# A change to a kernel

A Trainium2 kernel in raw Bass. Each change is traced through the code before it is run; then its result is given, and at the end why.

## The inputs

From the reference program:

~~~python
kernel_name = 'mk_gnn_ffn_d1_gnn_r32_6d5f16'
~~~

The reference program's inputs, by name, type and shape:

~~~text
x: float32 [3125, 256]
src: int32 [53125]
dst: int32 [53125]
L0_gnn_W1: float32 [256, 256]
L0_gnn_a1_src: float32 [4, 64]
L0_gnn_a1_dst: float32 [4, 64]
L0_gnn_b1: float32 [256]
L0_gnn_ln_g: float32 [256]
L0_gnn_ln_b: float32 [256]
L0_gnn_W2: float32 [256, 256]
L0_gnn_a2_src: float32 [1, 256]
L0_gnn_a2_dst: float32 [1, 256]
L0_gnn_b2: float32 [256]
L0_ffn_Wr: float32 [256, 8]
L0_ffn_br: float32 [8]
L0_ffn_ln_g: float32 [8, 256]
L0_ffn_ln_b: float32 [8, 256]
L0_ffn_W1: float32 [8, 256, 1024]
L0_ffn_b1: float32 [8, 1024]
L0_ffn_W2: float32 [8, 1024, 256]
L0_ffn_b2: float32 [8, 256]
~~~

## The kernel

This version passes the check below. Parts that the changes do not touch are left out, as marked.

~~~python
import numpy as np
import concourse.bass as bass
from concourse import mybir
from contextlib import ExitStack
P = 128
N, D = 3125, 256
HEADS, CH = 4, 64
E_IN = 53125
LOOPS = 625
EXPERTS, HID = 8, 1024
SLOPE, EPS = 0.2, 1e-5
NT = (N + P - 1) // P
LAST = N - (NT - 1) * P
NPAD = NT * P
ROWS = (E_IN + P - 1) // P
LOOP_ROWS = (LOOPS + P - 1) // P
EMPTY_ROW = ROWS + LOOP_ROWS
PAD_ROWS = EMPTY_ROW + 1
PAD_DST = 9999
WIN = 16
PER_TILE = P // WIN
NW = (N + WIN - 1) // WIN
NO_DST = NW * WIN
VISITS = 3
RUN = 32
KEYS = NT * WIN
SPAN = 3
WCOLS = NT * PER_TILE
W1T = HEADS * (CH + 1)
T1W = W1T + HEADS
W2T = D + 1
T2W = W2T + 1
GENW = W1T
SPREAD = 60.0
ND = 12
DW = ND * PER_TILE
B1 = ((0, 1),) + tuple((t, min(3, ND - t)) for t in range(1, ND, 3))
B2 = tuple((t, min(2, ND - t)) for t in range(0, ND, 2))
Q1, Q2 = len(B1) * NT, len(B2) * NT
PAIR = 5
PW = 2 * WIN
PAIRS = (NW - DW) // 2
EDGE_TILES = range(ND, NT)
GROUP_N, GROUP_V = (DW, PAIRS), (VISITS, PAIR)
GROUP_R = tuple(n * P // RUN for n in GROUP_V)
PER_STEP = 3
SLOTS1 = 3
SLOTS2 = 8
ROW_SLOTS = (3, 4)
W_AT, W_PAIR = SLOTS1 * HEADS * 384, PAIR * P
W2_AT = 3328
MAX_TILES = (2 * N + EXPERTS * (P - 1)) // P + EXPERTS - 1
SLOT_TILES = 96
CHOICE_ROWS = 2 * NPAD
SET = 5
FC = HID // P
XCHUNKS = (0, 6, 12, 18, NT)
BIG = 3.0e38
GCOLS = 424
GBATCH = GCOLS // 4
assert max(GROUP_N) <= P and DW * VISITS <= 512 and PAIR * P <= (PAD_ROWS - ROWS) * P
assert LOOP_ROWS <= ND and (NW - DW) % 2 == 0
assert MAX_TILES + NT + 1 <= SLOT_TILES
def windows_of(t):
    return [t * PER_TILE + i for i in range(PER_TILE) if t * PER_TILE + i < NW]
def visits_of(b):
    t0, k = B1[b]
    return [(w, v) for t in range(t0, t0 + k) for w in windows_of(t) for v in range(VISITS)]
FIRST_VISITS = visits_of(0)
N_FIRST = len(FIRST_VISITS)
VISITS_AT = {}
_u = N_FIRST
for _b in range(1, len(B1)):
    for _n, (_w, _v) in enumerate(visits_of(_b)):
        VISITS_AT.setdefault((_b - 1) * NT + _n // PER_STEP, []).append((_w, _v, _u))
        _u += 1
def last_pair(t):
    return min((t - ND + 1) * PER_TILE // 2, PAIRS) - 1
PAIR1 = [Q1 - 95 + p * 86 // PAIRS for p in range(PAIRS)]
PAIR2 = [3 + p * (Q2 - 15) // PAIRS for p in range(PAIRS)]
def at_step(steps):
    table = {}
    for n, q in enumerate(steps):
        table.setdefault(q, []).append(n)
    return table
PAIR1_AT, PAIR2_AT = at_step(PAIR1), at_step(PAIR2)
USES = [("window", w) for w in windows_of(0)]
for _q in range(Q1):
    USES += [("window", w) for w, v, u in VISITS_AT.get(_q, ()) if v == 0]
    USES += [("pair", p) for p in PAIR1_AT.get(_q, ())]
USE_OF = {_use: _n for _n, _use in enumerate(USES)}
class Group:
    def __init__(self, tiles, dense, end):
        self.tiles, self.dense, self.end = list(tiles), dense, end
def plan1():
    groups = [Group(range(t0, t0 + k), True, NT * (b + 1)) for b, (t0, k) in enumerate(B1)]
    for t in range(ND, NT, 2):
        tl = range(t, min(t + 2, NT))
        groups.append(Group(tl, False, PAIR1[last_pair(tl[-1])] + 8 * (2 - len(tl))))
    for g in groups:
        n = len(g.tiles)
        g.spread = [g.end + 1 + 2 * i for i in range(n)] if g.dense else []
        g.copy = [q + 2 for q in g.spread]
        g.norm = [q + 3 for q in g.spread] if g.dense else [g.end + 3 + i for i in range(n)]
        g.root = g.norm[-1] + 1
        g.refine = g.root + 1
    groups.sort(key=lambda g: g.refine)
    taken = [q for g in groups for q in g.spread]
    last = 0
    for g in groups:
        g.turn = []
        for i in range(len(g.tiles)):
            q = max(last + 2, g.refine + 1)
            while any(a - 2 < q < a + 3 for a in taken):
                q += 1
            g.turn.append(q)
            last = q
    return groups
def plan2():
    groups = [Group(range(t0, t0 + k), True, NT * (j + 1)) for j, (t0, k) in enumerate(B2)]
    groups += [Group([t], False, PAIR2[last_pair(t)] + 2) for t in EDGE_TILES]
    groups.sort(key=lambda g: g.end)
    last = turn = 0
    for g in groups:
        g.copy = []
        for i in range(len(g.tiles)):
            last = max(last + 1, g.end + 1 + 2 * i)
            g.copy.append(last)
        g.norm = [q + 1 for q in g.copy]
        g.root = g.norm[-1] + 1
        g.refine = g.root + 1
        g.turn = []
        for i in range(len(g.tiles)):
            turn = max(turn + 2, g.refine + 3)
            g.turn.append(turn)
    return groups
G1, G2 = plan1(), plan2()
ORDER1 = [t for g in G1 for t in g.tiles]
ORDER2 = [t for g in G2 for t in g.tiles]
E1 = {t: e for e, t in enumerate(ORDER1)}
E2 = {t: e for e, t in enumerate(ORDER2)}
ROOT1 = {id(g): n for n, g in enumerate(sorted(G1, key=lambda g: g.root))}
ROOTS2 = {(id(g), k): 4 + len(G1) + n + 1 for n, (_, g, k) in
          enumerate(sorted(((g.root + 2 * k, g, k) for g in G2 for k in range(2)), key=lambda a: (a[0], a[2], G2.index(a[1]))))}
END1 = max(g.turn[-1] for g in G1) + 8
END2 = max(g.turn[-1] for g in G2) + 8
def tiles_at(groups, what, q, late=0):
    return [(g, i, t) for g in groups for i, t in enumerate(g.tiles) if i < len(what(g)) and what(g)[i] + late == q]
SPREADS_BEFORE, TURNS_BEFORE = {}, {}
_a = _b = 0
for _q in range(END1):
    for _g, _i, _t in tiles_at(G1, lambda g: g.spread, _q):
        SPREADS_BEFORE["spread", _t], TURNS_BEFORE["spread", _t] = _a, _b
        _a += 1
    for _g, _i, _t in tiles_at(G1, lambda g: g.turn, _q):
        SPREADS_BEFORE["turn", _t], TURNS_BEFORE["turn", _t] = _a, _b
        _b += 1
ROWS_AT = {1 + 2 * _k: f"edge{_k}" for _k in range((len(EDGE_TILES) + 3) // 4)}
for _j in range(1, len(B2)):
    ROWS_AT[(_j - 1) * NT + 9] = _j
ROWS_OF, LOGITS_BEFORE, ROWS_BEFORE = {}, {}, {}
_a, _b = B1[0][1] + 1, 0
for _q in range(END2):
    if _q in ROWS_AT:
        ROWS_OF[_q], LOGITS_BEFORE["rows", _q] = _a, _b
        _a += 1
    for _g, _i, _t in tiles_at(G2, lambda g: g.turn, _q, 3):
        ROWS_BEFORE[_t] = _a
        _b += 1
VB2 = [B1[0][1]] + [ROWS_OF[(j - 1) * NT + 9] for j in range(1, len(B2))]
def build(nc, x, src, dst, g_w1, g_a1s, g_a1d, g_b1, g_lng, g_lnb, g_w2, g_a2s, g_a2d, g_b2,
          f_wr, f_br, f_lng, f_lnb, f_w1, f_b1, f_w2, f_b2, out):
    f32, i32, bf16, f16, u16 = (mybir.dt.float32, mybir.dt.int32, mybir.dt.bfloat16, mybir.dt.float16, mybir.dt.uint16)
    ALU, ACT, AX = mybir.AluOpType, mybir.ActivationFunctionType, mybir.AxisListType
    RED = bass.bass_isa.ReduceOp
    ds = bass.ds
    def dram(name, shape, dt=f32):
        return nc.dram_tensor(name, shape, dt, kind="Internal").ap()
    escr = dram("edge_runs", (PAD_ROWS * P, 1), i32)
    v_rows = dram("v_rows", (NT, HEADS, P))
    v_pairs = dram("v_pairs", (len(EDGE_TILES), P // PW, HEADS, PW))
    c_all = dram("counts_all", (2, NT, P, NT, P), u16)
    rows1 = dram("rows_1", (NPAD, T1W))
    rows2 = dram("rows_2", (NPAD, T2W))
    gen = dram("general_sums", (NPAD, GENW))
    xtab = dram("xtab", (NPAD, D))
    ytab = dram("ytab", (CHOICE_ROWS + P, D))
    with ExitStack() as ctx:
        def sb(name, shape, dt=f32):
            return ctx.enter_context(nc.sbuf_tensor(name, shape, dt))
        def sem(name):
            return ctx.enter_context(nc.semaphore(name))
        def sems(name, n):
            return [sem(f"{name}{k}") for k in range(n)]
        slots = sb("slots", [P, NT, T1W])
        h2t = sb("h2t", [P, NT, T2W])
        arena = sb("arena", [P, 12800])
        ring_a = sb("ring_a", [P, W_AT + 2 * W_PAIR])
        spare = sb("spare", [P, 2048])
        vbb = sb("vbb", [P, max(4224, 2560 + PAIR * T1W)])
        ohs = sb("ohs", [P, 4, VISITS, P], bf16)
        ohk = sb("ohk", [P, 8, KEYS], bf16)
        lo_s = sb("lo_s", [P, DW, VISITS], bf16)
        kk_s = sb("kk_s", [P, VISITS, DW])
        XB = sb("XB", [P, 2, 2, W1T])
        XE = sb("XE", [P, 2, 2, W1T])
        orow = sb("orow", [P, 5, D])
        xr = orow[:, 2:4, :]
        xn = sb("xn", [P, 4, D])
        xnT = sb("xnT", [P, 4, 2, P])
        st6 = sb("st6", [P, NT, 6])
        mv = sb("mv", [P, NT, 2])
        rstd = sb("rstd", [P, NT])
        vpe = sb("vpe", [P, NT])
        root = sb("root", [P, NT])
        rs1 = sb("rs1", [P, NT])
        rt2 = sb("rt2", [P, NT])
        tmp_c = sb("tmp_c", [P, NT])
        tmp_b = sb("tmp_b", [P, NT])
        rden = sb("rden", [P, 2, HEADS])
        es1 = sb("es1", [P, NT, HEADS])
        ed1 = sb("ed1", [P, NT, HEADS])
        es2 = h2t[:, :, W2T:W2T + 1]
        ed2 = sb("ed2", [P, NT, 1])
        p1 = sb("p1", [P, NT, HEADS])
        u1 = slots[:, :, W1T:T1W]
        v1 = sb("v1", [P, NT, HEADS])
        p2 = sb("p2", [P, NT, 1])
        pu2 = sb("pu2", [P, NT, 1])
        np2 = sb("np2", [P, NT, 1])
        v2 = sb("v2", [P, NT, 1])
        mm8 = sb("mm8", [P, 2 * HEADS])
        mx8 = sb("mx8", [2 * HEADS, 1])
        M8 = sb("M8", [P, 2 * HEADS])
        nm2 = sb("nm2", [P, 2])
        idx_e = sb("idx_e", [P, PAIRS * PAIR], i32)
        dst_e = sb("dst_e", [P, PAIRS * PAIR])
        hit = sb("hit", [P, PAIR * HEADS * PW])
        pe2 = sb("pe2", [P, 2, 2, PAIR])
        glx = sb("glx", [P, 16], i32)
        w1a = sb("w1a", [P, 2, D + 2 * HEADS])
        w2a = sb("w2a", [P, 2, D + 2])
        wr = sb("wr", [P, 2, EXPERTS])
        b1r = sb("b1r", [P, D])
        b2r = sb("b2r", [P, D])
        brr = sb("brr", [P, EXPERTS])
        vecs = sb("vecs", [P, P])
        cols = sb("cols", [P, 100])
        ident = sb("ident", [P, P])
        ones = sb("ones", [P, P])
        upper = sb("upper", [P, P])
        iota_i = ring_a[:, 0:KEYS].bitcast(i32)
        iota_w = sb("iota_w", [P, WCOLS])
        iota_p = iota_w[:, 0:P]
        iota_b = sb("iota_b", [P, P], bf16)
        iota_k = sb("iota_k", [P, KEYS], f16)
        wbase = sb("wbase", [P, WCOLS])
        part_i = sb("part_i", [P, 1], i32)
        part_f = sb("part_f", [P, 1])
        wb_p = sb("wb_p", [P, 2])
        edges = ring_a[:, 4 * 1024:4 * 1024 + 4 * ROWS]
        d_i, s_i, pk = (edges[:, k * ROWS:(k + 1) * ROWS].bitcast(i32) for k in range(3))
        d_f = edges[:, 3 * ROWS:4 * ROWS]
        pk_pad = sb("pk_pad", [P, 6], i32)
        dn_i = sb("dn_i", [P, 2], i32)
        ends_f = sb("ends_f", [P, 2])
        ends_i = sb("ends_i", [P, 2], i32)
        wfl = sb("wfl", [P, 2])
        wfk = sb("wfk", [P, SPAN])
        thk = sb("thk", [P, SPAN])
        cntk = sb("cntk", [P, SPAN])
        stw = sb("stw", [P, 4])
        r0_i = sb("r0_i", [P, 2], i32)
        r0_f = sb("r0_f", [P, 2])
        rows_i = sb("rows_i", [P, 2, max(GROUP_R)], i32)
        bad = sb("bad", [P, 4])
        fl_f = sb("fl_f", [P, 4])
        flags = sb("flags", [P, 2], i32)
        lg = sb("lg", [P, NT, EXPERTS])
        top = sb("top", [P, 2, NT])
        first = sb("first", [P, NT])
        gate = sb("gate", [P, 2, NT])
        valid = sb("valid", [P, NT])
        iota_m8 = sb("iota_m8", [P, EXPERTS])
        pos = sb("pos", [P, 2, NT])
        pos_i = sb("pos_i", [P, 2, NT], i32)
        pa = sb("pa", [P, 2, NT])
        pb = sb("pb", [P, 2, NT])
        pai = sb("pai", [P, 2, NT], i32)
        pbi = sb("pbi", [P, 2, NT], i32)
        cid = sb("cid", [P, 2, NT])
        cid_i = sb("cid_i", [P, 2, NT], i32)
        nt_i = sb("nt_i", [P, EXPERTS], i32)
        ntf = sb("ntf", [P, EXPERTS])
        ecum = sb("ecum", [P, EXPERTS])
        ebase = sb("ebase", [P, EXPERTS])
        etab = sb("etab", [P, 2, EXPERTS], i32)
        slot_g = sb("slot_g", [P, SLOT_TILES], i32)
        slot_s = vecs[:, 0:SLOT_TILES].bitcast(i32)
        gi = sb("gi", [P, 1], i32)
        si = sb("si", [P, 1], i32)
        arena_u = arena[:, :].bitcast(u16)
        C1 = [arena_u[:, (b % 2) * 9600:(b % 2) * 9600 + NT * k * P].rearrange("p (h n) -> p h n", h=NT) for b, (_, k) in enumerate(B1)]
        C2 = [arena_u[:, a:a + 6400].rearrange("p (t h n) -> p t h n", t=2, h=NT) for a in (9600, 0)]
        GL1 = [a.rearrange("p (k c) -> p k c", k=PAIR) for a in
               (arena[:, 9600:9600 + PAIR * T1W], arena[:, 11000:11000 + PAIR * T1W], vbb[:, 2560:2560 + PAIR * T1W])]
        GL2 = [arena[:, a:a + PAIR * T2W].rearrange("p (k c) -> p k c", k=PAIR) for a in (9600, 11000, 8000, 3200)]
        fw1 = [vbb[:, 2176:4224].rearrange("p (k n) -> p k n", k=2), arena[:, 5248:7296].rearrange("p (k n) -> p k n", k=2)]
        fw2 = [spare[:, :].rearrange("p (f n) -> p f n", f=FC),
               arena[:, 7296:9344].rearrange("p (f n) -> p f n", f=FC)]
        slots_f = slots[:, :, :].rearrange("p t c -> p (t c)")
        h2f = h2t[:, :, :].rearrange("p t c -> p (t c)")
        F, F2 = h2f[:, 600:600 + WCOLS], h2f[:, 800:800 + WCOLS]
        EC0, EC1 = GROUP_V[0] * P, GROUP_V[1] * P
        Gk = [h2f[:, 1000:1000 + EC0].bitcast(i32), h2f[:, 1000 + EC0:1000 + EC0 + EC1].bitcast(i32)]
        EDGE = 1000 + EC0 + EC1
        u_lo, u_hi, u_d = (h2f[:, EDGE + k * EC0:EDGE + (k + 1) * EC0].bitcast(i32) for k in range(3))
        f_lo, f_dl, f_v, f_kk = (h2f[:, EDGE + (3 + k) * EC0:EDGE + (4 + k) * EC0] for k in range(4))
        u_src, u_dst = (h2f[:, EDGE + k * EC1:EDGE + (k + 1) * EC1].bitcast(i32) for k in range(2))
        f_src, f_pdl, f_pv = (h2f[:, EDGE + (2 + k) * EC1:EDGE + (3 + k) * EC1] for k in range(3))
        junk = [arena[:, 8000 + k * ROWS:8000 + (k + 1) * ROWS] for k in range(SPAN + 1)]
        g_dl, g_ok = (arena[:, 8000 + k * GCOLS:8000 + (k + 1) * GCOLS] for k in range(2))
        S1 = [ring_a[:, k * HEADS * 384:(k + 1) * HEADS * 384] for k in range(SLOTS1)]
        S2 = [ring_a[:, k * 256:(k + 1) * 256] for k in range(SLOTS2)]
        W1 = [ring_a[:, W_AT + k * W_PAIR:W_AT + (k + 1) * W_PAIR].rearrange("p (e c) -> p e c", c=P) for k in range(2)]
        W2 = [ring_a[:, W2_AT + k * W_PAIR:W2_AT + (k + 1) * W_PAIR].rearrange("p (e c) -> p e c", c=P) for k in range(P // PW)]
        vb1 = vbb[:, 0:1536].rearrange("p (t h n) -> p t h n", h=HEADS, n=P)
        ve1 = [vbb[:, 1536 + k * 512:1536 + (k + 1) * 512] for k in range(2)]
        vb2 = [vbb[:, k * 256:(k + 1) * 256] for k in range(2)]
        ve2 = vbb[:, 512:512 + len(EDGE_TILES) * P]
        vT = F2[0:NT * HEADS, 0:P]
        Wg = ring_a[:, 0:NT * P].rearrange("p (s n) -> p s n", s=NT)
        OT = spare[:, 0:HEADS * 384].rearrange("p (h n) -> p h n", h=HEADS)
        Ct = spare[:, 0:1600].bitcast(u16).rearrange("p (s n) -> p s n", s=NT)
        gd_f, glo_f, ghi_f, gkk_f = (spare[:, k * GCOLS:(k + 1) * GCOLS] for k in range(4))
        a12 = spare[:, 0:4 * D].rearrange("p (l s c) -> p l s c", l=2, s=2)
        prod = spare[:, 4 * D:8 * D].rearrange("p (k s c) -> p k s c", k=2, s=2)
        ohb = h2f[:, 0:2 * NT * P].rearrange("p (k t n) -> p k t n", k=2, t=NT)
        oha = arena[:, 0:2 * NT * SLOT_TILES].rearrange("p (k t n) -> p k t n", k=2, t=NT)
        hid = ring_a[:, 0:HID].rearrange("p (f n) -> p f n", n=P)
        xg = ring_a[:, HID:HID + D]
        xeT = ring_a[:, HID + D:HID + 2 * D].rearrange("p (k n) -> p k n", k=2)
        ys = ring_a[:, HID + 2 * D:HID + 3 * D]
        yl = [arena[:, i * SET * 2 * D:(i + 1) * SET * 2 * D].rearrange("p (t c) -> p t c", t=SET) for i in range(NT // SET)]
        gb_u = orow[:, 0, 0:KEYS // 2].bitcast(u16).rearrange("p (h d) -> p h d", d=WIN)
        dst_g = [d_i, slots_f[:, 0:ROWS].bitcast(i32)]
        src_g = [s_i, slots_f[:, ROWS:2 * ROWS].bitcast(i32)]
        pk_g = [pk, slots_f[:, 2 * ROWS:3 * ROWS].bitcast(i32)]
        dl_g = [(g_dl, g_ok), (slots_f[:, 3 * ROWS:3 * ROWS + GCOLS], slots_f[:, 5 * ROWS:5 * ROWS + GCOLS])]
        lg2, ohm, cand, inc, pos_e = (ring_a[:, W2_AT + k * 200:W2_AT + (k + 1) * 200].rearrange("p (t e) -> p t e", e=EXPERTS) for k in range(5))
        slot_f, slot_e = (ring_a[:, W2_AT + 1400 + k * SLOT_TILES:W2_AT + 1400 + (k + 1) * SLOT_TILES] for k in range(2))
        oh = ring_a[:, W2_AT + 1000:W2_AT + 1400].rearrange("p (k t e) -> p k t e", k=2, e=EXPERTS)
        fb2 = vbb[:, 0:2 * D].rearrange("p (c n) -> p c n", c=2)
        edB = orow[:, 1, 0:P]
        diag = orow[:, 1, P:2 * P]
        gz = xr[:, 0, 0:NT]
        gl = xr[:, 0, 32:32 + NT]
        gm = xr[:, 0, 64:64 + NT]
        ge = xr[:, 0, 96:96 + NT]
        gmx = xr[:, 0, 128:129]
        gmy = xr[:, 0, 129:130]
        bank = [ctx.enter_context(nc.psum_tensor(f"bank{k}", [P, 512], f32)) for k in range(8)]
        HB = (0, 1, 4, 5)
        KEY_BANKS = ((0, 1), (6, 7))
        s_x = sems("x_loaded", 5)
        s_dst = sem("dst_loaded")
        s_srcl = sem("src_loaded")
        s_dn = sem("dst_next_loaded")
        s_w = sem("graph_weights_loaded")
        s_vec = sem("vectors_loaded")
        s_pool = sem("pool_constants")
        s_zero = sem("tail_zeroed")
        s_dve = sem("dve_chain")
        s_F = sem("window_counts_ready")
        s_st = sem("window_starts_summed")
        s_rows = sem("run_indices_ready")
        s_pk = sem("edges_packed")
        s_scr = sem("edges_written")
        s_rg = sems("edge_runs_gathered", 2)
        s_un = sem("edge_keys_ready")
        s_ut = sem("edge_keys_transposed")
        s_lk = sem("edge_keys_in_sbuf")
        s_gz = sem("general_sums_zeroed")
        s_vecT = sem("vectors_transposed")
        s_xn = sem("xn_ready")
        s_T = sem("tile_transposed")
        s_TS = sem("transposed_tile_in_sbuf")
        s_H = sem("tile_projected")
        s_HS = sem("projection_in_sbuf")
        s_HE = sem("scores_in_sbuf")
        s_var = sem("variances_ready")
        s_root = sem("roots_ready")
        s_m8 = sem("local_extremes")
        s_mT = sem("extremes_transposed")
        s_mx = sem("extremes_reduced")
        s_mb = sem("extremes_spread")
        s_em = sem("exponents_ready")
        s_ex = sem("weights_ready")
        s_fl = sem("flags_ready")
        s_vt = sem("v_table_ready")
        s_oh = sem("edge_onehots_ready")
        s_vis = sem("visits_summed")
        s_cw = sem("window_in_sbuf")
        s_dg = sem("extra_loops_added")
        s_cst = sems("counts_stored", 2)
        s_cld = sems("counts_loaded", 2)
        s_vT = sem("v_transposed")
        s_vTs = sem("v_transposed_in_sbuf")
        s_vd = sem("v_rows_written")
        s_vl = sem("v_rows_loaded")
        s_scl = sem("table_scaled")
        s_vb = sem("v_rows_spread")
        s_vbs = sem("v_rows_in_sbuf")
        s_r = sem("excess_ready")
        s_a = sem("weights_block_ready")
        s_mm = sem("step_summed")
        s_ot = sem("head_sums_in_sbuf")
        s_tr = sem("sums_transposed")
        s_xb = sem("sums_by_node_in_sbuf")
        s_gl = sems("general_sums_loaded", 2)
        s_xl = sems("x_tile_loaded", 2)
        s_ge1 = sems("general_edge_tile_loaded", 2)
        s_gl2 = sems("general_second_sums_loaded", 2)
        s_oe = sem("edge_tile_normalised")
        s_tab = sem("rows_1_stored")
        s_ht = sem("rows_2_stored")
        s_wz = sem("weight_columns_zeroed")
        s_ve = sems("edge_tile_v_rows_loaded", 2)
        s_g = sems("rows_gathered", 4)
        s_pw = sem("pair_weights_ready")
        s_pv = sem("pair_visits_summed")
        s_qd = sem("pair_sums_in_sbuf")
        s_pe = sem("pair_exponents_ready")
        s_on = sem("sums_normalised")
        s_xt = sems("tokens_written", 4)
        s_fw = sems("expert_weights_loaded", 2)
        s_gx = sem("gate_exponent_ready")
        s_ge = sem("gate_exp_done")
        s_ohm = sem("choices_ready")
        s_pre = sem("ranks_ready")
        s_ob = sem("slot_onehot_ready")
        s_ob2 = sem("slot_onehot_weighted")
        s_om = sem("slot_onehot_used")
        s_slot = sem("slots_ready")
        s_fwu = sem("expert_weights_used")
        s_gi = sem("token_indices_ready")
        s_xg = sem("tokens_gathered")
        s_xT = sem("tokens_transposed")
        s_xe = sem("expert_input_ready")
        s_h = sem("hidden_ready")
        s_hg = sem("hidden_activated")
        s_y = sem("expert_output_ready")
        s_ys = sem("expert_output_in_sbuf")
        s_sc = sem("results_scattered")
        s_yl = sems("results_loaded", NT // SET)
        s_o = sem("output_ready")
        s_out = sem("output_stored")
        s_all = sem("all_results_scattered")
        s_mark = sem("steps_marked")
        s_gch = sems("general_build_chain", 2)
        s_ged = sems("general_scores_in_sbuf", 2)
        s_gnode = sems("general_node_chain", 2)
        s_ge_in = sems("general_edges_in_and_counts_out", 2)
        s_go = sems("general_onehots_ready", 2)
        s_gv = sems("general_visits_summed", 2)
        s_gc = sems("general_window_free", 2)
        s_gct = sems("general_counts_in_and_sums_out", 2)
        s_gcr = sems("general_counts_ready", 2)
        s_gdi = sems("general_diag_ready", 2)
        s_geb = sems("general_scores_spread", 2)
        s_gmx = sems("general_max_local", 2)
        s_gma = sems("general_max_global", 2)
        s_gsh = sems("general_shifted", 2)
        s_gex = sems("general_exp_done", 2)
        s_gw = sems("general_weights_ready", 2)
        s_gsm = sems("general_tile_summed", 2)
        s_gxs = sems("general_tile_copied", 2)
        s_gen = sem("general_done")
        class Chain:
            def __init__(self, eng, sem_):
                self.eng, self.sem, self.n, self.i = eng, sem_, 0, None
            def link(self, ins):
                self.n += 1
                ins.then_inc(self.sem, 1)
                at = self.n if self.i is None else self.i * self.per + (self.n - self.first * self.per)
                self.eng.wait_ge(self.sem, at)
            def enter(self, i, first, per):
                self.i, self.first, self.per, self.start = i, first, per, self.n
            def leave(self, passes):
                assert self.n - self.start == self.per, (self.n - self.start, self.per)
                self.n = self.start + self.per * passes
                self.i = None
        def after(eng, sem_, value):
            if value > 0:
                eng.wait_ge(sem_, value)
        def slot_of(n):
            if n < PAIRS:
                k = n % ROW_SLOTS[0]
                return GL1[k], s_g[k], 16 * PAIR * (n // ROW_SLOTS[0] + 1)
            k = (n - PAIRS) % ROW_SLOTS[1]
            before = len(range(k, PAIRS, ROW_SLOTS[0])) if k < ROW_SLOTS[0] else 0
            return GL2[k], s_g[k], 16 * PAIR * (before + (n - PAIRS) // ROW_SLOTS[1] + 1)
        def block_of(t):
            return next(b for b, (t0, k) in enumerate(B1) if t0 <= t < t0 + k)
        def tiles1(b):
            return range(B1[b][0], B1[b][0] + B1[b][1])
        def bank_of(use):
            return bank[4 + USE_OF[use] % 2]
        def spread_of(g):
            return g.spread
        def copy_of(g):
            return g.copy
        def norm_of(g):
            return g.norm
        def turn_of(g):
            return g.turn
        def slice_of(g):
            return slice(g.tiles[0], g.tiles[-1] + 1)
        block = ctx.enter_context(nc.Block())
        @block.sync
        def _(sp):
# ... lines 522 to 540 left out
            def block_rows(b):
                t0, k = B1[b]
                sp.wait_ge(s_r, b * NT)
                sp.dma_start(vb1[:, 0:k, :, :].rearrange("p t h n -> p (t h n)"),
                             v_rows[t0:t0 + k].rearrange("t h n -> (t h n)").unsqueeze(0).partition_broadcast(P)).then_inc(s_vl, 16)
            def edge_tile_rows(t):
                if t - 2 >= ND:
                    sp.wait_ge(s_pw, last_pair(t - 2) + 1)
                sp.dma_start(ve1[t % 2], v_pairs[t - ND].rearrange("w h d -> (w h d)").unsqueeze(0).partition_broadcast(P)).then_inc(s_ve[t % 2], 16)
            def store_counts(b):
                for i, t in enumerate(tiles1(b)):
                    sp.wait_ge(s_cw, (t + 1) * PER_TILE)
                    if t < LOOP_ROWS:
                        sp.wait_ge(s_dg, t + 1)
                    sp.dma_start(c_all[0, t], C1[b][:, :, i * P:(i + 1) * P]).then_inc(s_cst[b % 2], 16)
            def load_counts(j):
                t0, k = B2[j]
                for i in range(k):
                    sp.dma_start(C2[j % 2][:, i, :, :], c_all[0, t0 + i]).then_inc(s_cld[j % 2], 16)
            edge_tile_rows(ND)
            edge_tile_rows(ND + 1)
# ... lines 562 to 567 left out
            for q in range(END1):
# ... lines 569 to 579 left out
                for t in EDGE_TILES:
                    if t >= ND + 2 and q == PAIR1[last_pair(t - 2)]:
                        edge_tile_rows(t)
                if q == (len(B1) - 1) * NT + 3:
# ... lines 584 to 586 left out
                    load_counts(0)
                if q == Q1:
                    sp.wait_ge(s_a, Q1)
                    load_counts(1)
                    sp.dma_start(fw1[0], f_w1[0].rearrange("(k p) n -> p k n", p=P)).then_inc(s_fw[0], 16)
# ... lines 592 to 597 left out
            for q in range(END2):
# ... lines 599 to 604 left out
                if q % NT == 0 and 0 < q // NT < len(B2) - 1:
                    sp.wait_ge(s_a, Q1 + q)
                    load_counts(q // NT + 1)
                if q == Q2:
                    sp.wait_ge(s_a, Q1 + Q2)
                    sp.dma_start(fb2[:, 0, :], f_b2[0:1, :].partition_broadcast(P)).then_inc(s_fw[0], 16)
                    sp.dma_start(fb2[:, 1, :], f_b2[1:2, :].partition_broadcast(P)).then_inc(s_fw[1], 16)
# ... lines 612 to 632 left out
        def _(pool):
# ... lines 634 to 650 left out
            def general_layer(layer, heads):
                with pool.Fori(0, NT) as t:
                    for h in range(heads):
                        with pool.Fori(0, P) as n:
                            at = t * (heads * P) + (h * P + n)
                            pool.wait_ge(s_gmx[layer], at + 1)
                            pool.sem_inc(s_mark, 1)
                            pool.partition_all_reduce(gmy, gmx, P, RED.max).then_inc(s_gma[layer], 1)
            def gather_rows(n, table, width):
                to, s_in, _ = slot_of(n)
                m = n % PAIRS
                before = n - ROW_SLOTS[n // PAIRS] if m >= ROW_SLOTS[n // PAIRS] else -1
                for k in range(PAIR):
                    after(pool, s_pv, before * PAIR + k + 1 if before >= 0 else 0)
                    pool.indirect_dma_start(to[:, k, 0:width], None, table,
                                            bass.IndirectOffsetOnAxis(idx_e[:, m * PAIR + k:m * PAIR + k + 1], 0)).then_inc(s_in, 16)
# ... lines 667 to 673 left out
            pool.wait_ge(s_lk, 2)
            for n in range(PAIRS):
                gather_rows(n, rows1, T1W)
            pool.wait_ge(s_mm, Q1 * HEADS)
            pool.wait_ge(s_pv, PAIRS * PAIR)
            pool.memset(ring_a[:, W2_AT:W2_AT + P // PW * W_PAIR], 0.0).then_inc(s_wz, 1)
            pool.wait_ge(s_ht, 16 * NT)
            for n in range(PAIRS, PAIRS + ROW_SLOTS[1]):
                gather_rows(n, rows2, T2W)
            pool.wait_ge(s_fl, 2)
# ... lines 684 to 686 left out
            pool.wait_ge(s_gen, 2)
            for n in range(PAIRS + ROW_SLOTS[1], 2 * PAIRS):
                gather_rows(n, rows2, T2W)
            for k in range(2):
# ... lines 691 to 698 left out
            def gather_tokens(g):
                pool.wait_ge(s_gi, g + 1)
                pool.sem_inc(s_mark, 1)
                pool.indirect_dma_start(xg, None, xtab, bass.IndirectOffsetOnAxis(gi[:, 0:1], 0)).then_inc(s_xg, 16)
            def scatter_results(n):
                pool.wait_ge(s_ys, n + 1)
                pool.sem_inc(s_mark, 1)
                pool.indirect_dma_start(ytab, bass.IndirectOffsetOnAxis(si[:, 0:1], 0), ys, None).then_inc(s_sc, 16)
# ... lines 707 to 717 left out
        def _(act):
# ... lines 719 to 738 left out
            def root_of(tiles, n):
                act.wait_ge(s_var, n)
                act.activation(root[:, tiles], vpe[:, tiles], ACT.Sqrt).then_inc(s_root, 1)
            def window_out(w):
                t = w // PER_TILE
                b = block_of(t)
                act.wait_ge(s_vis, (w + 1) * VISITS)
                if b >= 2 and w == B1[b][0] * PER_TILE:
                    act.wait_ge(s_a, (b - 1) * NT)
                    act.wait_ge(s_cst[b % 2], 16 * sum(B1[a][1] for a in range(b % 2, b - 1, 2)))
                i, wi = t - B1[b][0], w % PER_TILE
                act.activation(C1[b][:, :, i * P + wi * WIN:i * P + (wi + 1) * WIN],
                               bank_of(("window", w))[:, 0:KEYS].rearrange("p (h d) -> p h d", d=WIN), ACT.Copy).then_inc(s_cw, 1)
            def keys_out(g):
                act.wait_ge(s_ut, g + 1)
                n = GROUP_N[g]
                a, b = (bank[k][:, 0:GROUP_V[g] * n].rearrange("p (v w) -> p w v", w=n) for k in KEY_BANKS[g])
                if g == 0:
                    act.activation(lo_s[:, :, :], a, ACT.Copy)
                    act.activation(kk_s[:, :, :].rearrange("p v w -> p w v"), b, ACT.Copy).then_inc(s_lk, 1)
                else:
                    act.activation(idx_e[:, :].rearrange("p (w v) -> p w v", v=PAIR), a, ACT.Copy)
                    act.activation(dst_e[:, :].rearrange("p (w v) -> p w v", v=PAIR), b, ACT.Copy).then_inc(s_lk, 1)
# ... lines 762 to 783 left out
            def weights(layer, p, second, v, esm, edm, power):
                act.wait_ge(s_em, layer + 1)
                act.activation(v[:, :, :], edm, ACT.Exp, scale=SLOPE - 1.0).then_inc(s_ex, 1)
                act.activation(p[:, :, :], esm, ACT.Exp)
                act.activation(second, esm, ACT.Exp, scale=power).then_inc(s_ex, 1)
# ... lines 789 to 826 left out
            def sums_out(b):
                n = B1[b][1] * P
                after(act, s_tr, B1[b][0])
                for h in range(HEADS):
                    act.wait_ge(s_mm, ((b + 1) * NT - 1) * HEADS + h + 1)
                    act.activation(OT[0:CH + 1, h, 0:n], bank[h][0:CH + 1, 0:n], ACT.Copy).then_inc(s_ot, 1)
            def pair_out(p):
                t, k = ND + p // (P // PW), p % (P // PW)
                i = (t - ND) % 2
                act.wait_ge(s_pv, (p + 1) * PAIR)
                if k == 0:
                    after(act, s_oe, t - ND - 1)
                for h in range(HEADS):
                    ins = act.activation(XE[2 * WIN * k:2 * WIN * (k + 1), i, 0, h * (CH + 1):(h + 1) * (CH + 1)],
                                         bank_of(("pair", p))[2 * WIN * h:2 * WIN * (h + 1), h * (CH + 1):(h + 1) * (CH + 1)], ACT.Copy)
                ins.then_inc(s_qd, 1)
# ... lines 843 to 904 left out
            def hooks2(q):
                for g, i, t in tiles_at(G2, copy_of, q):
                    e = E2[t]
                    after(act, s_on, ND + e - 1)
                    if g.dense:
                        j = t // 2
                        act.wait_ge(s_mm, Q1 * HEADS + (j + 1) * NT)
                        sums = bank[(j % 2) * 2 + t % 2]
                    else:
                        act.wait_ge(s_pv, (PAIRS + last_pair(t) + 1) * PAIR)
                        sums = bank[4 + t % 2]
                    act.activation(XB[:, e % 2, 0, 0:W2T], sums[:, 0:W2T], ACT.Copy).then_inc(s_xb, 1)
# ... lines 917 to 925 left out
            def rows_out(n):
                act.wait_ge(s_vb, n + 1)
                what = next((what for q, what in ROWS_AT.items() if ROWS_OF[q] == n), 0)
                if isinstance(what, str):
                    k = int(what[-1])
                    m = len(EDGE_TILES[k * 4:k * 4 + 4]) * P
                    act.activation(ve2[:, k * 512:k * 512 + m], bank[7][:, 0:m], ACT.Copy).then_inc(s_vbs, 1)
                else:
                    m = B2[what][1] * P
                    act.activation(vb2[what % 2][:, 0:m], bank[7][:, 0:m], ACT.Copy).then_inc(s_vbs, 1)
            def exponents(p):
                n = PAIRS + p
                g, s_in, there = slot_of(n)
                act.wait_ge(s_in, there)
                after(act, s_pw, n - 1)
                act.activation(pe2[:, n % 2, 0, :], g[:, :, W2T], ACT.Exp, bias=nm2[:, 0:1])
                act.activation(pe2[:, n % 2, 1, :], g[:, :, W2T], ACT.Exp, bias=nm2[:, 1:2], scale=SLOPE).then_inc(s_pe, 1)
            rows_out(B1[0][1])
            q2 = 0
            for j, (t0, k) in enumerate(B2):
                for s in range(NT):
                    m = q2
                    if s == 0:
                        act.wait_ge(s_vbs, VB2[j] + 1)
                    after(act, s_mm, (Q1 * HEADS + m - SLOTS2 + 1) if m >= SLOTS2 else 0)
                    act.activation(S2[m % SLOTS2][:, 0:k * P], vb2[j % 2][:, 0:k * P], ACT.Relu,
                                   scale=pu2[:, s, 0:1], bias=np2[:, s, 0:1]).then_inc(s_r, 1)
# ... lines 953 to 983 left out
        def _(pe):
# ... lines 985 to 994 left out
            def wait_bank(use):
                n = USE_OF[use]
                if n >= 2:
                    kind, k = USES[n - 2]
                    if kind == "window":
                        pe.wait_ge(s_cw, k + 1)
                    else:
                        pe.wait_ge(s_qd, k + 1)
            def visit(w, v, u):
                if v == 0:
                    wait_bank(("window", w))
                pe.wait_ge(s_oh, u + 1)
                pe.matmul(bank_of(("window", w))[:, 0:KEYS], ohs[:, w % 4, v, :], ohk[:, u % 8, :], start=(v == 0), stop=(v == VISITS - 1)).then_inc(s_vis, 1)
            def keys_T(g):
                pe.wait_ge(s_un, g + 1)
                n = GROUP_N[g]
                for k, f in zip(KEY_BANKS[g], ((f_lo, f_kk), (f_src, f_pdl))[g]):
                    for v in range(GROUP_V[g]):
                        ins = pe.transpose(bank[k][:, v * n:(v + 1) * n], f[0:n, v * P:(v + 1) * P], ident[0:n, 0:n])
                ins.then_inc(s_ut, 1)
# ... lines 1015 to 1038 left out
            def extremes(layer, heads):
                pe.wait_ge(s_m8, layer + 1)
                pe.transpose(bank[6][0:2 * heads, 0:P], mm8[:, 0:2 * heads], ident[:, :]).then_inc(s_mT, 1)
                pe.wait_ge(s_mx, layer + 1)
                if layer == 0:
                    pe.matmul(bank[6][:, 272:276], ones[:, :], bad[:, :], start=True, stop=True)
                pe.matmul(bank[6][:, 256:256 + 2 * heads], mx8[0:2 * heads, 0:1].broadcast_to([2 * heads, P]),
                          ident[0:2 * heads, 0:2 * heads], start=True, stop=True).then_inc(s_mb, 1)
            def general_layer(layer, heads, table, width):
                with pe.Fori(0, NT) as t:
                    for h in range(heads):
                        pe.wait_ge(s_gdi[layer], t * heads + (h + 1))
                        pe.matmul(bank[0][:, 0:P], ones[:, :], diag, start=True, stop=True).then_inc(s_geb[layer], 1)
                        pe.wait_ge(s_gw[layer], t * heads + (h + 1))
                        for s in range(NT):
                            ins = pe.matmul(bank[1][:, h * width:(h + 1) * width], Wg[:, s, :], table(s, h), start=(s == 0), stop=(s == NT - 1))
                        ins.then_inc(s_gsm[layer], 1)
# ... lines 1056 to 1062 left out
                def columns(w, jj, start=False, stop=False):
                    pe.wait_ge(s_go[layer], w * GBATCH + jj + 1)
                    for k in range(4):
                        ins = pe.matmul(bank[4][:, 0:KEYS], ohs[:, k, 0, :], ohk[:, k, :], start=(start and k == 0), stop=(stop and k == 3))
                    ins.then_inc(s_gv[layer], 1)
# ... lines 1068 to 1085 left out
            def pair(n, width, weights_of, sums, start, stop):
                for k in range(PAIR):
                    pe.matmul(sums[:, 0:width], weights_of(k), slot_of(n)[0][:, k, 0:width],
                              start=(start and k == 0), stop=(stop and k == PAIR - 1)).then_inc(s_pv, 1)
            def edge_pair1(p):
                wait_bank(("pair", p))
                pe.wait_ge(s_pw, p + 1)
                pair(p, W1T, lambda k: W1[p % 2][:, k, :], bank_of(("pair", p)), True, True)
# ... lines 1094 to 1151 left out
            pe.wait_ge(s_cw, DW)
            pe.wait_ge(s_qd, PAIRS)
            with pe.If(wide2 > 0):
                general_build(1)
                general_layer(1, 1, lambda s, h: h2t[:, s, 0:W2T], W2T)
            def spread_rows(tiles):
                for i, t in enumerate(tiles):
                    ins = pe.matmul(bank[7][:, i * P:(i + 1) * P], v2[:, t, 0:1].broadcast_to([P, P]), ident[:, :], start=True, stop=True)
                ins.then_inc(s_vb, 1)
            def rows_at(q):
                if q in ROWS_AT:
                    what = ROWS_AT[q]
                    pe.wait_ge(s_vbs, ROWS_OF[q])
                    pe.wait_ge(s_HE, 2 * NT + LOGITS_BEFORE["rows", q])
                    if isinstance(what, str):
                        spread_rows(EDGE_TILES[int(what[-1]) * 4:int(what[-1]) * 4 + 4])
                    else:
                        spread_rows(range(B2[what][0], B2[what][0] + B2[what][1]))
            def edge_pair2(p):
                t, k = ND + p // (P // PW), p % (P // PW)
                if k == 0 and t - 2 >= ND:
                    pe.wait_ge(s_xb, ND + E2[t - 2] + 1)
                pe.wait_ge(s_pw, PAIRS + p + 1)
                pair(PAIRS + p, W2T, lambda m: W2[k][:, m, :], bank[4 + t % 2], k == 0, p == last_pair(t))
            def hooks2(q):
                for g, i, t in tiles_at(G2, turn_of, q):
# ... lines 1178 to 1194 left out
            for j, (t0, kt) in enumerate(B2):
                for s in range(NT):
                    if s == 0 and j >= 2:
                        pe.wait_ge(s_xb, ND + E2[B2[j - 2][0] + B2[j - 2][1] - 1] + 1)
                    pe.wait_ge(s_a, Q1 + q2 + 1)
                    for i in range(kt):
                        ins = pe.matmul(bank[(j % 2) * 2 + i][:, 0:W2T], S2[q2 % SLOTS2][:, i * P:(i + 1) * P], h2t[:, s, 0:W2T],
# ... lines 1202 to 1223 left out
            def tokens_T(g):
                pe.wait_ge(s_xg, g * 16 + 16)
                for k in range(2):
                    ins = pe.transpose(bank[2][:, k * P:(k + 1) * P], xg[:, k * P:(k + 1) * P], ident[:, :])
                ins.then_inc(s_xT, 1)
# ... lines 1229 to 1253 left out
        def _(v):
# ... lines 1255 to 1269 left out
            v.wait_ge(s_dst, 16)
            link(v.tensor_scalar(d_f[:, :], d_i[:, :], float(NO_DST), None, ALU.min))
            link(v.tensor_copy(ends_i[:, :], d_f[:, 0:ROWS:ROWS - 1]))
            link(v.tensor_scalar(ends_i[:, :], ends_i[:, :], 4, None, ALU.arith_shift_right))
# ... lines 1274 to 1320 left out
            def row_stats(source, tiles):
                for t in tiles:
                    ins = v.bn_stats(st6[:, t, :], source(t))
                link(ins)
                for t in tiles:
                    ins = v.bn_aggr(mv[:, t, :], st6[:, t, :])
                link(ins)
            def ask_root(tiles):
                link(v.tensor_scalar(vpe[:, tiles], mv[:, tiles, 1], EPS, None, ALU.add))
                v.sem_inc(s_var, 1)
            def refine(tiles, n):
                v.wait_ge(s_root, n)
                link(v.reciprocal(rstd[:, tiles], root[:, tiles]))
                link(v.tensor_tensor(tmp_c[:, tiles], rstd[:, tiles], rstd[:, tiles], ALU.mult))
                link(v.tensor_tensor(tmp_c[:, tiles], tmp_c[:, tiles], vpe[:, tiles], ALU.mult))
                link(v.tensor_scalar(tmp_c[:, tiles], tmp_c[:, tiles], -0.5, 1.5, ALU.mult, ALU.add))
                link(v.tensor_tensor(rstd[:, tiles], rstd[:, tiles], tmp_c[:, tiles], ALU.mult))
# ... lines 1338 to 1346 left out
            def score_columns(wa, layer, heads):
                for k in range(2):
                    for sd in range(2):
                        ins = v.tensor_tensor(prod[:, k, sd, :], wa[:, k, 0:D], a12[:, layer, sd, :], ALU.mult)
                link(ins)
                for sd in range(2):
                    ins = v.tensor_reduce(wa[:, :, D + sd * heads:D + (sd + 1) * heads],
                                          prod[:, :, sd, :].rearrange("p k (h c) -> p k h c", h=heads), AX.X, ALU.add)
                link(ins)
# ... lines 1356 to 1375 left out
            def unpack_pairs():
                v.wait_ge(s_rg[1], 16 * GROUP_R[1])
                v.wait_ge(s_ut, 1)
                r = slice(0, GROUP_N[1])
                e = Gk[1][r]
                v.tensor_scalar(u_src[r], e, 0xFFF, None, ALU.bitwise_and)
                link(v.tensor_scalar(u_dst[r], e, 12, None, ALU.logical_shift_right))
                v.tensor_copy(f_src[r], u_src[r])
                link(v.tensor_scalar(f_pdl[r], u_dst[r], wb_p[r, 1:2], None, ALU.subtract))
                v.sem_inc(s_un, 1)
            def onehots(w, k, u):
                if k == 0:
                    after(v, s_vis, (w - 3) * VISITS)
                    v.tensor_tensor(ohs[:, w % 4, :, :], iota_b[:, :].unsqueeze(1).broadcast_to([P, VISITS, P]),
                                    lo_s[:, w, :].unsqueeze(2).broadcast_to([P, VISITS, P]), ALU.is_equal)
                after(v, s_vis, u - 7)
                v.tensor_scalar(ohk[:, u % 8, :], iota_k[:, :], kk_s[:, k, w:w + 1], None, ALU.is_equal).then_inc(s_oh, 1)
# ... lines 1393 to 1414 left out
            def tables(layer, heads, es, ed, p, npv, vv):
                link(v.tensor_reduce(mm8[:, 0:heads], es[:, :, :].rearrange("p t h -> p h t"), AX.X, ALU.max))
                link(v.tensor_reduce(mm8[:, heads:2 * heads], es[:, :, :].rearrange("p t h -> p h t"), AX.X, ALU.min))
                link(v.tensor_scalar(mm8[:, heads:2 * heads], mm8[:, heads:2 * heads], -1.0, None, ALU.mult))
                v.sem_inc(s_m8, 1)
# ... lines 1420 to 1447 left out
            def general_build(layer):
                def at_once(ins, n):
                    ins.then_inc(s_gch[layer], 1)
                    v.wait_ge(s_gch[layer], n)
# ... lines 1452 to 1455 left out
                at_once(v.memset(ghi_f, 0.0), 3)
                v.tensor_scalar(gd_f[:, 0:ROWS], d_i[:, :], float(NO_DST), None, ALU.min)
                at_once(v.tensor_scalar(gd_f[:, ROWS:ROWS + LOOP_ROWS], glx[:, 8:8 + LOOP_ROWS], float(NO_DST), None, ALU.min), 4)
                n = 4
                for of, at in ((s_i[:, :], slice(0, ROWS)), (glx[:, 0:LOOP_ROWS], slice(ROWS, ROWS + LOOP_ROWS))):
# ... lines 1461 to 1467 left out
                def onehots_of(jj):
                    for k in range(4):
                        col = jj * 4 + k
                        lo = glo_f[:, col:col + 1] if isinstance(col, int) else glo_f[:, ds(col, 1)]
                        kk = gkk_f[:, col:col + 1] if isinstance(col, int) else gkk_f[:, ds(col, 1)]
                        v.tensor_scalar(ohs[:, k, 0, :], iota_b[:, :], lo, None, ALU.is_equal)
                        ins = v.tensor_scalar(ohk[:, k, :], iota_k[:, :], kk, None, ALU.is_equal)
                    ins.then_inc(s_go[layer], 1)
# ... lines 1476 to 1503 left out
                            def at_once(ins, k):
                                ins.then_inc(s_gnode[layer], 1)
                                v.wait_ge(s_gnode[layer], at * 6 + k)
# ... lines 1507 to 1529 left out
            def scale(t):
                row = slots[:, t, 0:W1T].rearrange("p (h c) -> p h c", c=CH + 1)
                v.tensor_tensor(row, row, p1[:, t, :].unsqueeze(2).broadcast_to([P, HEADS, CH + 1]), ALU.mult).then_inc(s_scl, 1)
            def onehots_at(q):
                for w, k, u in VISITS_AT.get(q, ()):
                    onehots(w, k, u)
            def hits(n, copies):
                p, m = n % PAIRS, copies * PW
                after(v, s_pw, n)
                o = hit[:, 0:PAIR * m]
                v.tensor_tensor(o.rearrange("p (e k d) -> p e k d", e=PAIR, k=copies),
                                iota_w[:, 1:1 + PW].unsqueeze(1).unsqueeze(1).broadcast_to([P, PAIR, copies, PW]),
                                dst_e[:, p * PAIR:(p + 1) * PAIR].unsqueeze(2).unsqueeze(2).broadcast_to([P, PAIR, copies, PW]), ALU.is_equal)
                return o.rearrange("p (e m) -> p e m", e=PAIR)
# ... lines 1544 to 1559 left out
            def pair_weights2(p):
                n = PAIRS + p
                t, k = ND + p // (P // PW), p % (P // PW)
                if p == 0:
# ... lines 1564 to 1572 left out
                def of_edge(a):
                    return a.unsqueeze(2).broadcast_to([P, PAIR, PW])
# ... lines 1575 to 1578 left out
            def hooks1(q):
                for g, i, t in tiles_at(G1, norm_of, q):
                    if g.dense:
                        v.wait_ge(s_xb, t + 1)
                        v.wait_ge(s_gl[t % 2], 16 * (t // 2 + 1))
                        X = XB[:, t % 2, ds(bad1, 1), :]
                        o, s_done = orow[:, i, :], s_on
                    else:
                        v.wait_ge(s_qd, last_pair(t) + 1)
                        v.wait_ge(s_ge1[i], 16 * ((t - ND) // 2 + 1))
                        X = XE[:, i, ds(bad1, 1), :]
                        o, s_done = orow[:, 3 + i, :], s_oe
                    X = X.rearrange("p o (h c) -> p (o h) c", c=CH + 1)
# ... lines 1592 to 1618 left out
            for b, (t0, k) in enumerate(B1):
                for s in range(NT):
                    if s == 0:
                        v.wait_ge(s_cw, (t0 + k) * PER_TILE)
                        for t in range(t0, min(t0 + k, LOOP_ROWS)):
                            m = min(P, LOOPS - t * P)
                            c = C1[b][0:m, t, (t - t0) * P:(t - t0 + 1) * P]
                            link(v.tensor_tensor(c, c, ident[0:m, :], ALU.add))
# ... lines 1627 to 1653 left out
            def hooks2(q):
                for g, i, t in tiles_at(G2, norm_of, q):
# ... lines 1656 to 1659 left out
                    X = XB[:, e % 2, ds(wide2, 1), 0:W2T].rearrange("p o c -> p (o c)")
# ... lines 1661 to 1694 left out
            for j, (t0, k) in enumerate(B2):
                for s in range(NT):
                    if s == 0:
                        v.wait_ge(s_cld[j % 2], 16 * sum(B2[a][1] for a in range(j % 2, j + 1, 2)))
                    q2 = j * NT + s
                    v.wait_ge(s_r, Q1 + q2 + 1)
                    a = S2[q2 % SLOTS2][:, 0:k * P].rearrange("p (t n) -> p t n", n=P)
                    v.scalar_tensor_tensor(a, a, p2[:, s, 0:1], C2[j % 2][:, 0:k, s, :], ALU.add, ALU.mult).then_inc(s_a, 1)
                    for p in PAIR2_AT.get(q2 + 1, ()):
                        pair_weights2(p)
# ... lines 1705 to 1708 left out
            def over_e(a):
                return a.unsqueeze(2).broadcast_to([P, NT, EXPERTS])
# ... lines 1711 to 1715 left out
            for k in range(2):
# ... lines 1717 to 1719 left out
                link(v.tensor_tensor(cand[:, :, :], cand[:, :, :], i8, ALU.mult))
                link(v.tensor_reduce(first[:, :], cand[:, :, :], AX.X, ALU.min))
                link(v.tensor_tensor(oh[:, k, :, :], over_e(first[:, :]), i8, ALU.is_equal))
                if k == 0:
# ... lines 1724 to 1777 left out
            def token_indices(g):
                v.tensor_copy(gi[:, :], slot_g[:, ds(g, 1)] if not isinstance(g, int) else slot_g[:, g:g + 1]).then_inc(s_gi, 1)
            def expert_input(g, e):
                v.wait_ge(s_xT, g + 1)
                for k in range(2):
                    gain, bias = ((cols[:, 64 + k:65 + k], cols[:, 80 + k:81 + k]) if isinstance(e, int) else
                                  (cols[:, ds(e * 2 + (64 + k), 1)], cols[:, ds(e * 2 + (80 + k), 1)]))
                    ins = v.tensor_scalar(xeT[:, k, :], bank[2][:, k * P:(k + 1) * P], gain, bias, ALU.mult, ALU.add)
                ins.then_inc(s_xe, 1)
            def results(g, c):
                v.wait_ge(s_y, g + 1)
                v.wait_ge(s_sc, g * 16 + 16)
                v.tensor_copy(si[:, :], slot_s[:, ds(g, 1)])
                v.tensor_tensor(ys, bank[3][:, 0:D], fb2[:, c, :], ALU.add).then_inc(s_ys, 1)
# ... lines 1792 to 1827 left out
_INS = ['x', 'src', 'dst', 'L0_gnn_W1', 'L0_gnn_a1_src', 'L0_gnn_a1_dst', 'L0_gnn_b1', 'L0_gnn_ln_g', 'L0_gnn_ln_b',
        'L0_gnn_W2', 'L0_gnn_a2_src', 'L0_gnn_a2_dst', 'L0_gnn_b2', 'L0_ffn_Wr', 'L0_ffn_br', 'L0_ffn_ln_g',
        'L0_ffn_ln_b', 'L0_ffn_W1', 'L0_ffn_b1', 'L0_ffn_W2', 'L0_ffn_b2']
def edge_rows(a, spare, loops):
    rows = np.full((PAD_ROWS * P,), spare, a.dtype)
    rows[:E_IN] = a
    rows[ROWS * P:ROWS * P + LOOPS] = loops
    return rows.reshape(PAD_ROWS, P)
def kernel(**inputs):
# ... lines 1837 to 1841 left out
    for name in _INS:
# ... lines 1843 to 1846 left out
        args.append(nc.dram_tensor(f"in_{name}", a.shape, mybir.dt.from_np(a.dtype), kind="ExternalInput").ap())
    out = nc.dram_tensor("out_x", (N, D), mybir.dt.float32, kind="ExternalOutput").ap()
# ... lines 1849 to 1852 left out
~~~

## The check

Each version is built for the chip and then run in the instruction-level simulator with its race detector on. The run must end, and the outputs must be finite and agree with the reference within bounds. A version can fail by a data race, a semaphore race, a deadlock, NaN or inf, wrong values, a read of memory that it has not written, or a refusal by the build. The simulator fills memory that was never written with NaN and refuses most reads of bytes that still belong to an earlier tile.

## Change 1, to the kernel above

~~~diff
--- before.py
+++ after.py
@@ -34,7 +34,7 @@
 SPREAD = 60.0
 ND = 12
 DW = ND * PER_TILE
-B1 = ((0, 1),) + tuple((t, min(3, ND - t)) for t in range(1, ND, 3))
+B1 = tuple((t, min(3, ND - t)) for t in range(0, ND, 3))
 B2 = tuple((t, min(2, ND - t)) for t in range(0, ND, 2))
 Q1, Q2 = len(B1) * NT, len(B2) * NT
 PAIR = 5
@@ -76,7 +76,7 @@
         _u += 1
 def last_pair(t):
     return min((t - ND + 1) * PER_TILE // 2, PAIRS) - 1
-PAIR1 = [Q1 - 95 + p * 86 // PAIRS for p in range(PAIRS)]
+PAIR1 = [27 + p * 70 // PAIRS for p in range(PAIRS)]
 PAIR2 = [3 + p * (Q2 - 15) // PAIRS for p in range(PAIRS)]
 def at_step(steps):
     table = {}
@@ -84,7 +84,7 @@
         table.setdefault(q, []).append(n)
     return table
 PAIR1_AT, PAIR2_AT = at_step(PAIR1), at_step(PAIR2)
-USES = [("window", w) for w in windows_of(0)]
+USES = [("window", w) for t in range(B1[0][0], B1[0][0] + B1[0][1]) for w in windows_of(t)]
 for _q in range(Q1):
     USES += [("window", w) for w, v, u in VISITS_AT.get(_q, ()) if v == 0]
     USES += [("pair", p) for p in PAIR1_AT.get(_q, ())]
@@ -301,7 +301,7 @@
         si = sb("si", [P, 1], i32)
         arena_u = arena[:, :].bitcast(u16)
         C1 = [arena_u[:, (b % 2) * 9600:(b % 2) * 9600 + NT * k * P].rearrange("p (h n) -> p h n", h=NT) for b, (_, k) in enumerate(B1)]
-        C2 = [arena_u[:, a:a + 6400].rearrange("p (t h n) -> p t h n", t=2, h=NT) for a in (9600, 0)]
+        C2 = [arena_u[:, a:a + 6400].rearrange("p (t h n) -> p t h n", t=2, h=NT) for a in (0, 9600)]
         GL1 = [a.rearrange("p (k c) -> p k c", k=PAIR) for a in
                (arena[:, 9600:9600 + PAIR * T1W], arena[:, 11000:11000 + PAIR * T1W], vbb[:, 2560:2560 + PAIR * T1W])]
         GL2 = [arena[:, a:a + PAIR * T2W].rearrange("p (k c) -> p k c", k=PAIR) for a in (9600, 11000, 8000, 3200)]
~~~

### Trace

1. The diff, hunk by hunk.
   - `B1`: five blocks (0,1),(1,3),(4,3),(7,3),(10,2) become four of three tiles. `Q1` goes from 125 to 100. This touches `C1`, `vb1`, the step counts and `plan1`.
   - `PAIR1`: steps 30..114 become 27..95. This touches banks 4/5, `GL1`, `ve1`, `plan1`.
   - `USES`: the prologue windows follow `B1[0]`, so 24 instead of 8.
   - `C2`: the bases swap to (0, 9600) in u16 elements.

2. Prologue windows. `visits_of(0)` gives 24·3 = 72 visits, so `N_FIRST` = 72. `VISITS_AT` puts one window on each of steps 0..23, 25..48 and 50..73. `USES` starts with windows 0..23, and `bank_of` alternates banks 4 and 5. Does the bank release still match? `wait_bank` for use n waits for use n-2's `s_cw` or `s_qd`. Windows come before pairs at a step in `USES`. The printed helpers follow the new table. The prologue's calls are left out.

3. `C1` and `C2`. Each C1 block is 25·384 = 9600 u16: even blocks 0..9600, odd 9600..19200. The last block, 3, is now odd, so `load_counts(0)` must use the even area. C2[0] = 0..6400 does. It lands on block 2, whose multiplies end at step 74; the load is at q = 78, with the preceding three lines left out. C2[1] = 9600..16000 is loaded at q = 100 after `sp.wait_ge(s_a, Q1)`. In floats the C2 areas are 0..3200 and 4800..8000. `GL2` at 3200..4490, 8000..9290, 9600 and 11000 misses both. The swap follows the block parity.

4. Loop counts. `store_counts` needs `s_dg` t+1 for t < 5. The vector loop adds tiles 0,1,2 in block 0 and 3,4 in block 1. Block 2's `window_out` waits for `s_cst[0]` ≥ 16·3, matching three stores. `vb1[:, 0:3]` fits 1536 columns. These close.

5. `fw1[0]` covers vbb 2176..4224, overlapping `GL1[2]` (2560..3880). The last pair on slot 2 is 47, at 27 + 65 = 92. The load follows s_a ≥ 100. The weights ring has three slots, so step 99 should follow step 96's matmuls, but both that reuse wait and PE's pair calls are left out. No fault is shown.

6. `plan1` by hand. Spread steps are 26,28,30; 51,53,55; 76,78,80; 101,103,105. The test `a - 2 < q < a + 3` bars turns from 25..32, 50..57, 75..82 and 100..107.
   - Dense group 0: refine 35, turns 36,38,40.
   - Tiles 12,13: end 36, norms 39,40, refine 42, turns 43,45.
   - Tiles 14,15: end 48, norms 51,52, refine 54, turns 58,60.
   - Dense group 1: refine 60, turns 62,64,66.
   - Tiles 16,17: end 59, norms 62,63, refine 65, turns 68,70.
   - Tiles 18,19: end 27 + 43 = 70, norms 73,74, refine 76. The turn candidate 77 is barred up to 82, so turns are 83,85.
   - Dense group 2: refine 85, turns 87,89,91.
   - Tiles 20,21: end 27 + 54 = 81, norms 84,85.

7. Is an edge row reused too early? `o, s_done = orow[:, 3 + i, :], s_oe` gives tiles 19 and 21 (both i = 1) the same `orow[:, 4, :]`. Tile 21's norm is step 85; tile 19's turn is also step 85. Tile 20's norm at 84 follows tile 18's turn at 83, so only the second tile collides.

8. Which goes first at step 85? `hooks1` opens with `for g, i, t in tiles_at(G1, norm_of, q)`, so norms come before anything later in that hook. A turn needs the group's refined `rstd` and its unnormalised row. If it consumes `orow` at its own step, tile 19's row has already been replaced by tile 21's. The turn body is partly left out, so this offset is an inference.

9. Comparison with the old schedule: tiles 12,13 turn at 49,58 and tiles 14,15 norm at 58,59; tiles 16,17 turn at 83,85 and tiles 18,19 norm at 86,87. Each row's turn is at least one step earlier than its next norm. That excludes a late turn and is what the new steps lose. Remaining new reuses keep order: 95,96 after 93,95; 106 after 99; dense norms 104,106,108 after 87,89,91.

10. Both accesses would be on the vector queue with the hook's chained waits, so this would be an ordered overwrite rather than an unordered pair. Tile 19 would be finite rows normalised with its own mean and `rstd` over tile 21's data. Layer 2 then spreads the error. The buffer swaps hold; the turn/norm tie ranks first, subject to the unseen turn body. Wrong values are forecast.

Verdict before the run: it gives wrong values (chance of passing: 27 in 100).

### Result

The version passed the check. It also gave the right result on a Trainium2 chip.

## Why change 1 passed

A near version failed with a data race:

~~~text
RaceCondition: Single-core race (core 0)
READ(arena) without proper synchronization with prior op WRITE(arena) that updates counts_loaded0 to 16, but this READ only waited on counts_loaded0 >= 0. The prior op is SDMA packets on HWDGE queue of SP (qSPDynamicHW) engines 0,1,2,3,4,5,6,7,8,9,10,11,12,13,14,15 (#105 on engine 0).
Prior Instruction I-259 :  SP DMACopy wait:S[weights_block_ready]>=75 out=[dt.uint16@arena_set+9600:[[25600, 128], [1, 3200]]] in=[dt.uint16@counts_all_set:[[3200, 128], [1, 3200]]] queue=qSPDynamicHW mode=Copy oob_is_err=True cce_op=AluOpType.bypass single_packet=False ant_dge_precooked=True  update:S[counts_loaded0]+=16
[cut]
~~~

From that version to this one:

~~~diff
--- before.py
+++ after.py
@@ -302,5 +302,5 @@
         arena_u = arena[:, :].bitcast(u16)
         C1 = [arena_u[:, (b % 2) * 9600:(b % 2) * 9600 + NT * k * P].rearrange("p (h n) -> p h n", h=NT) for b, (_, k) in enumerate(B1)]
-        C2 = [arena_u[:, a:a + 6400].rearrange("p (t h n) -> p t h n", t=2, h=NT) for a in (9600, 0)]
+        C2 = [arena_u[:, a:a + 6400].rearrange("p (t h n) -> p t h n", t=2, h=NT) for a in (0, 9600)]
         GL1 = [a.rearrange("p (k c) -> p k c", k=PAIR) for a in
                (arena[:, 9600:9600 + PAIR * T1W], arena[:, 11000:11000 + PAIR * T1W], vbb[:, 2560:2560 + PAIR * T1W])]
~~~

The most exposed place is the hand-over of `arena` from `C1` to `C2`. With four blocks the last, block 3, is odd, and `(b % 2) * 9600` puts it at u16 9600..19200. Vector reads it until step 99. `load_counts(0)` is issued at `q == (len(B1) - 1) * NT + 3`, which is 78. Its wait, printed in the message, is `weights_block_ready` >= 75, so only blocks 0 to 2 are known to be consumed.

With `for a in (0, 9600)`, C2[0] fills 0..6400, the area of finished block 2. C2[1], 9600..16000, is loaded after `sp.wait_ge(s_a, Q1)`, that is 100.

The near version kept `(9600, 0)`. Its message shows the SP copy into `arena_set+9600` after the wait for 75, against a READ of `arena` that waited on `counts_loaded0` >= 0. The reader is not named; likely it is a block 3 multiply. The deciding rule comes from the code: the first reload may only use the area whose block its wait covers. With five blocks the last was block 4, even, so base 9600 belonged to finished block 3. The simulator run passed, and the chip run separately gave the right result.

The trace in hindsight. Step 8's inference did not hold, though the norms do open `hooks1` as it says, and step 10 ranked that inference first. The tie in step 7 recounts correctly: tile 19's turn and tile 21's norm both fall on step 85, and both use `o, s_done = orow[:, 3 + i, :], s_oe` with i = 1. What was assumed is that the turn still needs the `orow` row at its own step.

The printed code does not show that. It declares a separate `xn = sb("xn", [P, 4, D])` with `s_xn`. The printed `refine` touches only `rstd`, `root`, `tmp_c` and `vpe`, and the lines of the turn that read the row are left out. An equal step number alone therefore did not prove an overwrite, and the inference should have lowered the forecast's confidence rather than carried it. The passing version has the same tie and produced right values, so the tie did no harm there; the exact order that makes it harmless was not shown.

Step 3 had the deciding point right: parity of the last block, load at 78, block 2 finished at 74. It should have led the verdict.

To carry over. When a change alters the number of blocks that alternate between two areas, recompute which area the last block holds, and check that the next phase's first load goes to the area its wait has released. Do not treat equal schedule step numbers as an overwrite until the read at that step is found.
